# Causal masking in the attention stage moved from TensorE accumulation to VectorE (row maxima) and GpSimd (probabilities), with a new order for the maxima

A Trainium2 kernel in raw Bass, reviewed for correctness before it was run.

## The reference

~~~python
import numpy as np
import jax
import jax.numpy as jnp
def _softmax(x, axis=-1):
    return jax.nn.softmax(x, axis=axis)
def _gelu(x):
    return jax.nn.gelu(x, approximate=True)
def _silu(x):
    return jax.nn.silu(x)
def _sigmoid(x):
    return jax.nn.sigmoid(x)
def _layernorm(x, axis=-1, eps=1e-05):
    m = jnp.mean(x, axis=axis, keepdims=True)
    v = jnp.var(x, axis=axis, keepdims=True)
    return (x - m) / jnp.sqrt(v + eps)
def _scatter_add(tgt, idx, src, axis=0):
    return tgt.at[idx].add(src)
def _segment_sum(src, seg, n):
    return jax.ops.segment_sum(src, seg, n)
kernel_name = 'mk_hybrid_d1_jaxref_r8_36182b'
def setup_inputs(seed: int=0):
    np.random.seed(seed)
    _w = jnp.asarray
    def _L0_attn_a_setup():
        import jax, jax.numpy as jnp
        import numpy as np
        import math
        B, T, D = (2, 512, 128)
        H = 16
        HEAD_DIM = D // H
        CHUNK = 64
        def chunked_attention(q, k, v, chunk_size, scale):
            Bq, Hq, Tq, hd = q.shape
            S = k.shape[2]
            nc = Tq // chunk_size
            q_chunks = q.reshape(Bq, Hq, nc, chunk_size, hd).transpose(2, 0, 1, 3, 4)
            starts = jnp.arange(nc, dtype=jnp.int32) * chunk_size
            k_pos = jnp.arange(S)
            def body(carry, xs):
                qc, start = xs
                scores = jnp.einsum('bhqd,bhkd->bhqk', qc, k) * scale
                q_pos = start + jnp.arange(chunk_size)
                causal_mask = k_pos[None, :] > q_pos[:, None]
                scores = jnp.where(causal_mask[None, None], -jnp.inf, scores)
                m = jnp.max(scores, axis=-1, keepdims=True)
                m = jnp.where(jnp.isinf(m), jnp.zeros_like(m), m)
                p = jax.nn.softmax(scores - m, axis=-1)
                oc = jnp.einsum('bhqk,bhkd->bhqd', p, v)
                return (carry, oc)
            _, outs = jax.lax.scan(body, None, (q_chunks, starts))
            return outs.transpose(1, 2, 0, 3, 4).reshape(Bq, Hq, Tq, hd)
        key = jax.random.key(seed)
        ks = jax.random.split(key, 9)
        s = 1.0 / math.sqrt(D)
        return {'x': jax.random.normal(ks[0], (B, T, D), dtype=jnp.float32), 'Wq': jax.random.normal(ks[1], (D, D), dtype=jnp.float32) * s, 'bq': jax.random.normal(ks[2], (D,), dtype=jnp.float32) * 0.01, 'Wk': jax.random.normal(ks[3], (D, D), dtype=jnp.float32) * s, 'bk': jax.random.normal(ks[4], (D,), dtype=jnp.float32) * 0.01, 'Wv': jax.random.normal(ks[5], (D, D), dtype=jnp.float32) * s, 'bv': jax.random.normal(ks[6], (D,), dtype=jnp.float32) * 0.01, 'Wo': jax.random.normal(ks[7], (D, D), dtype=jnp.float32) * s, 'bo': jax.random.normal(ks[8], (D,), dtype=jnp.float32) * 0.01}
    _L0_attn_a_in = _L0_attn_a_setup()
    def _L0_attn_b_setup():
        import jax, jax.numpy as jnp
        import numpy as np
        LANES = 4
        EPS = 1e-08
        def _rms_norm(z):
            return z * jax.lax.rsqrt(jnp.mean(z * z, axis=-1, keepdims=True) + EPS)
        def _combine(left, right, W):
            B, T, C = left.shape
            hd = C // LANES
            q = left.reshape(B, T, LANES, hd)
            k = right.reshape(B, T, LANES, hd)
            v = ((left + right) @ W).reshape(B, T, LANES, hd)
            scores = jnp.einsum('btld,btmd->btlm', q, k) * hd ** (-0.5)
            att = jax.nn.softmax(scores, axis=-1)
            z = jnp.einsum('btlm,btmd->btld', att, v)
            denom = (1.0 + jnp.arange(LANES, dtype=z.dtype))[None, None, :, None]
            z = _rms_norm(z) / denom
            return left + z.reshape(B, T, C)
        def _pscan2(x, W, identity):
            B, T, C = x.shape
            d = 1
            while d < T:
                ident = jnp.broadcast_to(identity.astype(x.dtype), (B, d, C))
                shifted = jnp.concatenate([ident, x[:, :-d]], axis=1)
                x = _combine(shifted, x, W)
                d *= 2
            return x
        def _reference_tuple_inner(x, W_up, W_v, W_proj, identity, W_scan_raw):
            U, _, Vt = jnp.linalg.svd(W_scan_raw, full_matrices=False)
            W = U @ Vt
            q = x @ W_up.T
            v = x @ W_v.T
            q = _pscan2(q, W, identity)
            Y = q * v @ W_proj.T
            return (Y, q)
        key = jax.random.key(seed)
        ks = jax.random.split(key, 6)
        B, T, C = (4, 256, 128)
        s = 0.02
        x = jax.random.normal(ks[0], (B, T, C), dtype=jnp.float32)
        W_up = jax.random.normal(ks[1], (C, C), dtype=jnp.float32) * s
        W_v = jax.random.normal(ks[2], (C, C), dtype=jnp.float32) * s
        W_proj = jax.random.normal(ks[3], (C, C), dtype=jnp.float32) * s
        identity = jax.random.uniform(ks[4], (C,), dtype=jnp.float32)
        W_scan_raw = jax.random.normal(ks[5], (C, C), dtype=jnp.float32) * s
        return {'x': x, 'W_up': W_up, 'W_v': W_v, 'W_proj': W_proj, 'identity': identity, 'W_scan_raw': W_scan_raw}
    _L0_attn_b_in = _L0_attn_b_setup()
    def _L0_ffn_setup():
        import jax, jax.numpy as jnp
        import numpy as np
        key = jax.random.key(seed)
        k1, k2, k3, k4 = jax.random.split(key, 4)
        B, T, M = (4, 256, 128)
        E, F = (16, 512)
        x = jax.random.normal(k1, (B, T, M), dtype=jnp.float32) * 0.02
        Wg = jax.random.normal(k2, (M, E), dtype=jnp.float32) * 0.02
        w1 = jax.random.normal(k3, (E, M, F), dtype=jnp.float32) * 0.02
        w2 = jax.random.normal(k4, (E, F, M), dtype=jnp.float32) * 0.02
        return {'x': x, 'Wg': Wg, 'w1': w1, 'w2': w2}
    _L0_ffn_in = _L0_ffn_setup()
    _d = {'L0_attn_a_x': _L0_attn_a_in['x'], 'L0_attn_a_Wq': _L0_attn_a_in['Wq'], 'L0_attn_a_bq': _L0_attn_a_in['bq'], 'L0_attn_a_Wk': _L0_attn_a_in['Wk'], 'L0_attn_a_bk': _L0_attn_a_in['bk'], 'L0_attn_a_Wv': _L0_attn_a_in['Wv'], 'L0_attn_a_bv': _L0_attn_a_in['bv'], 'L0_attn_a_Wo': _L0_attn_a_in['Wo'], 'L0_attn_a_bo': _L0_attn_a_in['bo'], 'L0_attn_b_W_up': _L0_attn_b_in['W_up'], 'L0_attn_b_W_v': _L0_attn_b_in['W_v'], 'L0_attn_b_W_proj': _L0_attn_b_in['W_proj'], 'L0_attn_b_identity': _L0_attn_b_in['identity'], 'L0_attn_b_W_scan_raw': _L0_attn_b_in['W_scan_raw'], 'L0_ffn_Wg': _L0_ffn_in['Wg'], 'L0_ffn_w1': _L0_ffn_in['w1'], 'L0_ffn_w2': _L0_ffn_in['w2']}
    _x0 = _d['L0_attn_a_x']
    _d['L0_attn_a_x'] = jax.random.normal(jax.random.fold_in(jax.random.key(seed), 1), (2, 2048, 128), dtype=_x0.dtype)
    del _x0
    return _d
def reference(L0_attn_a_x, L0_attn_a_Wq, L0_attn_a_bq, L0_attn_a_Wk, L0_attn_a_bk, L0_attn_a_Wv, L0_attn_a_bv, L0_attn_a_Wo, L0_attn_a_bo, L0_attn_b_W_up, L0_attn_b_W_v, L0_attn_b_W_proj, L0_attn_b_identity, L0_attn_b_W_scan_raw, L0_ffn_Wg, L0_ffn_w1, L0_ffn_w2):
    def _L0_attn_a_ref(x, Wq, bq, Wk, bk, Wv, bv, Wo, bo):
        import jax, jax.numpy as jnp
        import numpy as np
        import math
        B, T, D = (2, 512, 128)
        H = 16
        HEAD_DIM = D // H
        CHUNK = 64
        def chunked_attention(q, k, v, chunk_size, scale):
            Bq, Hq, Tq, hd = q.shape
            S = k.shape[2]
            nc = Tq // chunk_size
            q_chunks = q.reshape(Bq, Hq, nc, chunk_size, hd).transpose(2, 0, 1, 3, 4)
            starts = jnp.arange(nc, dtype=jnp.int32) * chunk_size
            k_pos = jnp.arange(S)
            def body(carry, xs):
                qc, start = xs
                scores = jnp.einsum('bhqd,bhkd->bhqk', qc, k) * scale
                q_pos = start + jnp.arange(chunk_size)
                causal_mask = k_pos[None, :] > q_pos[:, None]
                scores = jnp.where(causal_mask[None, None], -jnp.inf, scores)
                m = jnp.max(scores, axis=-1, keepdims=True)
                m = jnp.where(jnp.isinf(m), jnp.zeros_like(m), m)
                p = jax.nn.softmax(scores - m, axis=-1)
                oc = jnp.einsum('bhqk,bhkd->bhqd', p, v)
                return (carry, oc)
            _, outs = jax.lax.scan(body, None, (q_chunks, starts))
            return outs.transpose(1, 2, 0, 3, 4).reshape(Bq, Hq, Tq, hd)
        Bx, Tx, Dx = x.shape
        scale = 1.0 / math.sqrt(HEAD_DIM)
        def proj(W, b):
            y = x @ W.T + b
            return y.reshape(Bx, Tx, H, HEAD_DIM).transpose(0, 2, 1, 3)
        q = proj(Wq, bq)
        k = proj(Wk, bk)
        v = proj(Wv, bv)
        out = chunked_attention(q, k, v, CHUNK, scale)
        out = out.transpose(0, 2, 1, 3).reshape(Bx, Tx, Dx)
        return out @ Wo.T + bo
    def _L0_attn_b_ref(x, W_up, W_v, W_proj, identity, W_scan_raw):
        import jax, jax.numpy as jnp
        import numpy as np
        LANES = 4
        EPS = 1e-08
        def _rms_norm(z):
            return z * jax.lax.rsqrt(jnp.mean(z * z, axis=-1, keepdims=True) + EPS)
        def _combine(left, right, W):
            B, T, C = left.shape
            hd = C // LANES
            q = left.reshape(B, T, LANES, hd)
            k = right.reshape(B, T, LANES, hd)
            v = ((left + right) @ W).reshape(B, T, LANES, hd)
            scores = jnp.einsum('btld,btmd->btlm', q, k) * hd ** (-0.5)
            att = jax.nn.softmax(scores, axis=-1)
            z = jnp.einsum('btlm,btmd->btld', att, v)
            denom = (1.0 + jnp.arange(LANES, dtype=z.dtype))[None, None, :, None]
            z = _rms_norm(z) / denom
            return left + z.reshape(B, T, C)
        def _pscan2(x, W, identity):
            B, T, C = x.shape
            d = 1
            while d < T:
                ident = jnp.broadcast_to(identity.astype(x.dtype), (B, d, C))
                shifted = jnp.concatenate([ident, x[:, :-d]], axis=1)
                x = _combine(shifted, x, W)
                d *= 2
            return x
        def _reference_tuple_inner(x, W_up, W_v, W_proj, identity, W_scan_raw):
            U, _, Vt = jnp.linalg.svd(W_scan_raw, full_matrices=False)
            W = U @ Vt
            q = x @ W_up.T
            v = x @ W_v.T
            q = _pscan2(q, W, identity)
            Y = q * v @ W_proj.T
            return (Y, q)
        return _reference_tuple_inner(x, W_up, W_v, W_proj, identity, W_scan_raw)[0]
    def _L0_ffn_ref(x, Wg, w1, w2):
        import jax, jax.numpy as jnp
        import numpy as np
        d = x.shape[-1]
        xr = x.reshape(-1, d)
        S = xr.shape[0]
        E = Wg.shape[1]
        C = (S + E - 1) // E
        gate = jax.nn.softmax(xr @ Wg, axis=-1)
        idx = jnp.argmax(gate, axis=1)
        gates_s = jnp.take_along_axis(gate, idx[:, None], axis=1)[:, 0]
        onehot = jax.nn.one_hot(idx, E, dtype=jnp.int32)
        loc = jnp.sum((jnp.cumsum(onehot, axis=0) - 1) * onehot, axis=1)
        valid = loc < C
        loc_pad = jnp.minimum(loc, C)
        dispatched = jnp.zeros((E, C + 1, d), dtype=x.dtype).at[idx, loc_pad].set(xr)
        dispatched = dispatched[:, :C]
        h = jax.nn.relu(jnp.einsum('ecm,emf->ecf', dispatched, w1))
        expert_out = jnp.einsum('ecf,efm->ecm', h, w2)
        gathered = expert_out[idx, jnp.minimum(loc, C - 1)]
        combined = gathered * (gates_s * valid.astype(x.dtype))[:, None]
        return combined.reshape(x.shape)
    x = L0_attn_a_x
    x = x + _L0_attn_a_ref(_layernorm(x, axis=-1), L0_attn_a_Wq, L0_attn_a_bq, L0_attn_a_Wk, L0_attn_a_bk, L0_attn_a_Wv, L0_attn_a_bv, L0_attn_a_Wo, L0_attn_a_bo)
    x = x + _L0_ffn_ref(_layernorm(x, axis=-1), L0_ffn_Wg, L0_ffn_w1, L0_ffn_w2)
    x = x + _L0_attn_b_ref(_layernorm(x, axis=-1), L0_attn_b_W_up, L0_attn_b_W_v, L0_attn_b_W_proj, L0_attn_b_identity, L0_attn_b_W_scan_raw)
    x = x + _L0_ffn_ref(_layernorm(x, axis=-1), L0_ffn_Wg, L0_ffn_w1, L0_ffn_w2)
    return x
_drawn_inputs = setup_inputs
def setup_inputs(seed=0):
    import zlib
    import numpy as np
    out = dict(_drawn_inputs(seed))
    spreads = {}
    factors = {'L0_attn_a_bq': 8.0,
     'L0_attn_a_bk': 8.0,
     'L0_attn_a_bv': 4.523,
     'L0_attn_a_bo': 4.973,
     'L0_ffn_Wg': 4.555,
     'L0_ffn_w1': 5.394,
     'L0_ffn_w2': 4.448}
    for name, (base, spread) in spreads.items():
        noise = np.random.default_rng([zlib.crc32(name.encode()), seed]).standard_normal(out[name].shape)
        drawn = base * np.exp(spread * noise) if base else spread * noise
        out[name] = jnp.asarray(drawn.astype(out[name].dtype))
    for name, factor in factors.items():
        out[name] = (out[name] * factor).astype(out[name].dtype)
    return out
~~~

## The kernel before

This version passed the check below.

Parts that the change does not touch are left out, as marked.

~~~python
import concourse.bass as bass
from concourse import mybir
from contextlib import ExitStack
fp32 = mybir.dt.float32
bf16 = mybir.dt.bfloat16
i32 = mybir.dt.int32
ALU = mybir.AluOpType
ACT = mybir.ActivationFunctionType
AX = mybir.AxisListType
P = 128
B, T, D = 2, 2048, 128
N = B * T
H = 16
HD = D // H
NT = N // P
EPS = 1e-5
MASKED = -1e30
LEAST = -3e38
NEWTON = (15 / 8, -10 / 8, 3 / 8)
class Steps:
    def __init__(self, engine, semaphore, base=0):
        self.engine, self.semaphore, self.base, self.n = engine, semaphore, base, 0
    def then(self, instruction):
        self.n += 1
        instruction.then_inc(self.semaphore, 1)
        self.engine.wait_ge(self.semaphore, self.base + self.n)
def stage_semaphores(nc, cx, prefix):
    taken = []
    cx.callback(nc.all_engine_barrier)
    cx.callback(nc.clear_and_free_semaphores, taken)
    def take(name):
        taken.append(nc.alloc_semaphore(name=prefix + name))
# ... lines 33 to 44 left out
def project(nc, c, x, Wq, bq, Wk, bk, Wv, bv, Wo, bo, Wscan, q_parts, k_parts):
    CH = 512
    NCH = N // CH
    TC = CH // P
    NB = NT // B
    with ExitStack() as cx:
        def sb(name, shape, dt=fp32):
            return cx.enter_context(nc.sbuf_tensor(name, shape, dt))
        def ps(name, shape=(P, CH)):
            return cx.enter_context(nc.psum_tensor(name, list(shape), fp32))
        sem = stage_semaphores(nc, cx, "project_")
        W_nat = sb("W_nat", [P, 4, D])
        W_T = sb("W_T", [P, 3, D])
# ... lines 58 to 100 left out
            sp.dma_start(bo_rows[:], bo.rearrange("(a d) -> a d", a=1).broadcast_to([P, D])).then_inc(b_loaded, 16)
            with sp.Fori(0, NCH // 2) as it:
                for u in range(2):
                    ch = it * 2 + u
                    sp.wait_ge(lo_done, ch * 2 + 2)
                    for a, dst in enumerate((q_parts, k_parts)):
                        sp.dma_start(dst.rearrange("a p t -> p a t")[:, :, bass.ds(ch * CH, CH)], parts[u][:, a, :, :])\
                          .then_inc(stored[u], 16)
            for u in range(2):
                sp.wait_ge(stored[u], 32 + 16 * NCH)
        @block.gpsimd
        def _(pool):
            for t, value in ((c.ident, 0.0), (c.ident_b, 0.0), (c.mask_b, 0.0), (c.mask_q, 0.0), (c.select, 0.0),
                             (ones, 1.0)):
                nc.gpsimd.memset(t[:], value).then_inc(made, 1)
            pool.wait_ge(made, 6)
            for m in (c.ident, c.ident_b):
                nc.gpsimd.affine_select(out=m[:], in_=m[:], compare_op=ALU.not_equal, fill=1.0, base=0,
                                        pattern=[[-1, P]], channel_multiplier=1).then_inc(made, 1)
            nc.gpsimd.affine_select(out=c.mask_b[:], in_=c.mask_b[:], compare_op=ALU.is_ge, fill=MASKED, base=0,
                                    pattern=[[-1, P]], channel_multiplier=1).then_inc(made, 1)
            nc.gpsimd.affine_select(out=c.mask_q[:], in_=c.mask_q[:], compare_op=ALU.is_ge, fill=MASKED, base=0,
                                    pattern=[[1, P]], channel_multiplier=-1).then_inc(made, 1)
            for g in range(4):
                pool.wait_ge(made, 10 + g)
                nc.gpsimd.affine_select(out=c.select[:], in_=c.select[:], compare_op=ALU.not_equal, fill=1.0,
                                        base=-32 * g, pattern=[[-1, HD + 1]], channel_multiplier=1).then_inc(made, 1)
            with pool.Fori(0, NCH // 2) as it:
                for u in range(2):
                    ch = it * 2 + u
                    pool.wait_ge(rstd_done, ch // (NCH // B) + 1)
                    sl = (slice(None), bass.ds(ch * TC, TC))
                    pool.wait_ge(xT_in_psum, ch + 1)
                    nc.gpsimd.tensor_tensor(centred[u][:], c.X[sl], mean[sl].unsqueeze(2).broadcast_to([P, TC, D]),
                                            ALU.subtract).then_inc(centred_done, 1)
                    pool.wait_ge(centred_done, ch + 1)
                    nc.gpsimd.tensor_tensor(xn[u][:], centred[u][:], rstd[sl].unsqueeze(2).broadcast_to([P, TC, D]),
                                            ALU.mult).then_inc(xn_ready, 1)
            pool.wait_ge(b_loaded, 64)
            pool.wait_ge(xn_ready, NCH)
            nc.gpsimd.tensor_tensor(c.X[:], c.X[:], bo_rows[:].unsqueeze(1).broadcast_to([P, NT, D]), ALU.add)\
              .then_inc(resid_done, 1)
            pool.wait_ge(resid_done, 1)
        @block.vector
        def _(dve):
            dve.sem_inc(v_done, 2)
            steps = Steps(dve, stat_steps)
            for b in range(B):
# ... lines 149 to 162 left out
            with dve.Fori(0, NCH // 2) as it:
                for u in range(2):
# ... lines 165 to 175 left out
                    nc.vector.tensor_tensor(c.V[:, :, bass.ds(ch, 1), :, :].rearrange("p h c i d -> p (c i) h d"),
                                            psV[u][:].rearrange("p (i h d) -> p i h d", i=TC, h=H),
                                            bv_rows[:].rearrange("p (h d) -> p h d", h=H).unsqueeze(1)
                                            .broadcast_to([P, TC, H, HD]), ALU.add).then_inc(v_done, 1)
            dve.wait_ge(norm_act, 2)
            nc.vector.reciprocal(norm[:, 2:3], norm[:, 1:2]).then_inc(norm_dve, 1)
# ... lines 182 to 187 left out
        def _(act):
            act.sem_inc(xT_copied, 2)
            act.sem_inc(full_done, 4)
            act.wait_ge(w_loaded, 80)
            nc.scalar.activation(squares[:], c.S_nat[:], ACT.Square, accum_out=norm[:, 0:1]).then_inc(norm_act, 1)
# ... lines 193 to 206 left out
                    for a in range(2):
                        act.wait_ge(qk_in_psum, ch * 2 + a + 1)
                        nc.scalar.activation(parts[u][:, a, 0, :], psQK[u][a][:], ACT.Identity,
                                             bias=bias_cols[:, a:a + 1])
                        nc.scalar.activation(full[u][:, a, :], psQK[u][a][:], ACT.Identity,
                                             bias=bias_cols[:, a:a + 1]).then_inc(full_done, 1)
        @block.tensor
        def _(pe):
            pe.sem_inc(xT_in_psum, 2)
            pe.sem_inc(v_in_psum, 2)
            for u in range(2):
                pe.sem_inc(stored[u], 32)
            pe.wait_ge(made, 8)
            pe.wait_ge(w_loaded, 80)
            for m in range(4):
                last = nc.tensor.transpose(psT[0][:, m * D:(m + 1) * D], W_nat[:, m, :], c.ident[:])
            last.then_inc(wT_in_psum, 1)
            pe.wait_ge(norm_act, 1)
            nc.tensor.matmul(psQK[0][0][:, 0:1], ones[:], norm[:, 0:1], start=True, stop=True).then_inc(norm_pe, 1)
            pe.wait_ge(norm_act, 2)
            pe.wait_ge(wT_copied, 2)
            with pe.Fori(0, NCH // 2) as it:
                for u in range(2):
                    ch = it * 2 + u
                    pe.wait_ge(xn_ready, ch + 1)
                    pe.wait_ge(xT_copied, ch + 1)
                    for i in range(TC):
                        last = nc.tensor.transpose(psT[u][:, i * P:(i + 1) * P], xn[u][:, i, :], c.ident[:])
                    last.then_inc(xT_in_psum, 1)
                    pe.wait_ge(xT_copied, ch + 3)
# ... lines 237 to 246 left out
            pe.wait_ge(xT_copied, NCH + 2)
            nc.tensor.transpose(psT[0][:, 0:D], c.S[:, 0, :], c.ident[:]).then_inc(norm_pe, 1)
def constants(nc, cx, c):
    def sb(name, shape, dt=fp32):
        return cx.enter_context(nc.sbuf_tensor(name, shape, dt))
    c.ident = sb("ident", [P, P])
    c.ident_b = sb("ident_b", [P, P], bf16)
    c.X = sb("X", [P, NT, D])
    c.S = sb("S_pair", [P, 2, D])
def attention_tensors(nc, cx, c):
    def sb(name, shape, dt=fp32):
        return cx.enter_context(nc.sbuf_tensor(name, shape, dt))
    c.mask_b = sb("mask_b", [P, P], bf16)
    c.mask_q = sb("mask_q", [P, P], bf16)
    c.select = sb("select", [P, HD + 1])
    c.V = sb("V", [P, H, 8, 4, HD])
    c.Wo_T = sb("Wo_T", [P, D])
    c.A_out = sb("A_out", [P, NT // B, B * H, HD])
    c.S_nat = sb("S_nat", [P, D])
def attend(nc, c, q_parts, k_parts, max_dram):
    NH = B * H
    NQ = T // P
    G = 4
    QW = T // G
    SCALE = HD ** -0.5
    R = 3
    ROWS = P
    MROW = P - 2
    STEPS = [(g, kt) for g in range(G) for kt in range(4 * g + 4)]
    NS = len(STEPS)
    NBATCH = NS // 4
    MIDDLE = 2
    GROUP_END = {g: sum(4 * f + 4 for f in range(g + 1)) // 4 - 1 for g in range(G)}
    MAXES = [(i, ck) for i in range(NQ) for ck in range(i // 4 + 1)]
    FIRST_MAXES = sum(i // 4 + 1 for i in range(NQ // 2))
    assert len(MAXES) == NS and FIRST_MAXES == 12
    with ExitStack() as cx:
        def sb(name, shape, dt=fp32):
            return cx.enter_context(nc.sbuf_tensor(name, shape, dt))
        def ps(name, shape=(P, 512), dt=fp32):
            return cx.enter_context(nc.psum_tensor(name, list(shape), dt))
        sem = stage_semaphores(nc, cx, "attend_")
        Q = [sb(f"Qs{r}", [ROWS, T], bf16) for r in range(R)]
        K = [sb(f"Ks{r}", [ROWS, T], bf16) for r in range(R)]
        Vp = [sb(f"Vp{r}", [P, NQ, 32]) for r in range(R)]
        probs = sb("probs", [P, 12, QW])
        probs0 = sb("probs0", [P, 4, QW])
        chunk_max = [sb(f"chunk_max{r}", [P, NQ, 4]) for r in range(R)]
        neg_max = [sb(f"neg_max{r}", [P, 2, NQ // 2]) for r in range(R)]
        neg_max_b = [sb(f"neg_max_b{r}", [P, 2, 2, NQ // 2], bf16) for r in range(R)]
        max_rows = [sb(f"max_rows{f}", [NQ, P], bf16) for f in range(2)]
        O_sb = [sb(f"O_sb{u}", [P, QW]) for u in range(2)]
        inv = sb("inv", [P, NQ])
        ones_row = sb("ones_row", [2, T], bf16)
        A = sb("A_newton", [P, D])
        A_b = sb("A_b", [P, D])
        Z = sb("Z_newton", [P, D])
        Y = sb("Y_newton", [P, D])
        a_ident = sb("a_ident", [P, D])
        b_tile = sb("b_tile", [P, D])
        ps_max = [ps(f"ps_max{u}") for u in range(R)]
        ps_s = [ps(f"ps_s{u}") for u in range(R)]
        ps_o = ps("ps_o")
        ps_misc = ps("ps_misc")
        comb3 = ps_misc[:, 0:16 * NQ].rearrange("p (i w) -> p i w", w=16)
        newton_ps = ps_misc[:, 256:512]
        rows_ps = ps_misc[0:NQ, 256:256 + P // 2].bitcast(bf16)
        stacks_loaded = [sem(f"stacks_loaded{r}") for r in range(R)]
        max_rows_loaded = [[sem(f"max_rows_loaded{r}{f}") for f in range(2)] for r in range(R)]
        max_rows_stored = [sem(f"max_rows_stored{f}") for f in range(2)]
        ones_loaded, made, v_staged = sem("ones_loaded"), sem("made_b"), sem("v_staged")
        max_scored, max_reduced = sem("max_scored"), sem("max_reduced")
        neg_max_steps = sem("neg_max_steps")
        rows_in_psum = sem("rows_in_psum")
        scored, exp_done, pv_done, o_copied = sem("scored"), sem("exp_done"), sem("pv_done"), sem("o_copied")
        combined, inv_done = sem("combined"), sem("inv_done")
        misc_read = sem("misc_read")
        newton_mm, newton_pool = sem("newton_mm"), sem("newton_pool")
        block = cx.enter_context(nc.Block())
        def sections(engine, section):
            section(-1, -1, 2, False, True)
            section(0, 0, 0, True, True)
            with engine.Fori(0, (NH - 2) // R) as it:
                for u in range(R):
                    section(it * R + (u + 1), it + (u + 1) // R, (u + 1) % R, True, True)
            section(NH - 1, (NH - 1) // R, (NH - 1) % R, True, False)
        def following(j, r):
            return (j + 1, 0) if r == R - 1 else (j, r + 1)
        def preceding(j, r):
            return (j - 1, R - 1) if r == 0 else (j, r - 1)
        def wait(engine, semaphore, value):
            if not isinstance(value, int) or value > 0:
                engine.wait_ge(semaphore, value)
        def reads(s, name, nxt=True):
            if not isinstance(s, int) or s > 0:
                order = ["rows1", "A", "comb", "Y", "rows0", "X", "end"]
                if not nxt:
                    order.remove("rows0")
                return s * 6 + order.index(name)
            return ["rows0 of head 0", "rows1", "A", "Y", "rows0", "X", "end"].index(name) if s == 0 else 0
        @block.sync
        def _(sp):
# ... lines 349 to 354 left out
            def place_max_rows(s, j, r, f):
                if f:
                    sp.wait_ge(misc_read, reads(s, "rows1") + 1)
                else:
                    sp.wait_ge(misc_read, reads(s - 1, "rows0") + 1)
                sp.dma_start(max_dram[f], max_rows[f][:])\
                  .then_inc(max_rows_stored[f], 16)
                sp.wait_ge(max_rows_stored[f], s * 16 + 16)
                sp.dma_start(Q[r][MROW:, f * T // 2:(f + 1) * T // 2],
                             max_dram[f].rearrange("(a i) q -> a (i q)", a=2)).then_inc(max_rows_loaded[r][f], 16)
            def section(s, j, r):
                place_max_rows(s, j, r, 1)
                if not isinstance(s, int) or s < NH - 2:
                    sp.wait_ge(scored, s * NS)
                    load(s + 2, *following(*following(j, r)))
                if not isinstance(s, int) or s < NH - 1:
                    place_max_rows(s + 1, *following(j, r), 0)
            sp.wait_ge(made, 14)
            load(0, 0, 0)
            load(1, 0, 1)
            for r in range(R):
                sp.dma_start(K[r][MROW:, :], ones_row[:]).then_inc(ones_loaded, 16)
            place_max_rows(0, 0, 0, 0)
            place_max_rows(0, 0, 0, 1)
# ... lines 379 to 386 left out
        def _(pool):
            n = 0
            for t, value in [(t, 0.0) for t in Vp] + [(t, LEAST) for t in chunk_max] + [(probs0, 0.0), (ones_row, 1.0)] \
                    + [(t, 0.0) for t in Q + K]:
                nc.gpsimd.memset(t[:], value).then_inc(made, 1)
                n += 1
            pool.wait_ge(made, n)
            for t in Vp:
                nc.gpsimd.memset(t[:, :, HD:HD + 1], 1.0).then_inc(made, 1)
            nc.gpsimd.memset(b_tile[:], NEWTON[1])
            nc.gpsimd.tensor_scalar(a_ident[:], c.ident[:], NEWTON[0], None, ALU.mult).then_inc(made, 1)
            pool.wait_ge(made, n + R + 1)
            def section(s, j, r, exp, nxt):
                if nxt:
                    h, b = (s + 1) % H, (s + 1) // H
                    wait(pool, pv_done, (s - 1) * NBATCH + 1)
                    nc.gpsimd.tensor_copy(Vp[(r + 1) % R][:, :, 0:HD], c.V[:, bass.ds(h, 1), bass.ds(b * 4, 4), :, :]
                                          .rearrange("p h c i d -> p (h c i) d")).then_inc(v_staged, 1)
                if exp:
                    pool.wait_ge(misc_read, reads(s, "A") + 1)
                    nc.gpsimd.tensor_tensor(A_b[:], A[:], b_tile[:], ALU.mult).then_inc(newton_pool, 1)
                    pool.wait_ge(newton_pool, s * 2 + 1)
                    nc.gpsimd.tensor_tensor(Z[:], A_b[:], a_ident[:], ALU.add).then_inc(newton_pool, 1)
            sections(pool, section)
        @block.vector
        def _(dve):
            dve.wait_ge(made, 18)
            def negate_maxima(s, r, f):
                half = neg_max_b[r][:, f]
                nc.vector.tensor_reduce(neg_max[r][:, f, :], chunk_max[r][:, f * NQ // 2:(f + 1) * NQ // 2, :],
                                        axis=AX.X, op=ALU.max, negate=True).then_inc(neg_max_steps, 1)
                dve.wait_ge(neg_max_steps, s * 6 + (3 * f + 1))
                nc.vector.tensor_copy(half[:, 0, :], neg_max[r][:, f, :]).then_inc(neg_max_steps, 1)
                dve.wait_ge(neg_max_steps, s * 6 + (3 * f + 2))
                nc.vector.tensor_tensor(half[:, 1, :], neg_max[r][:, f, :], half[:, 0, :], ALU.subtract)\
                  .then_inc(neg_max_steps, 1)
            def normalise(s):
                dve.wait_ge(combined, s * G)
                nc.vector.reciprocal(inv[:], comb3[:, :, HD]).then_inc(inv_done, 1)
                dve.wait_ge(inv_done, s)
                nc.vector.tensor_tensor(c.A_out[:, :, bass.ds(s - 1, 1), :].rearrange("p i s d -> p i (s d)"),
                                        comb3[:, :, 0:HD], inv[:].unsqueeze(2).broadcast_to([P, NQ, HD]), ALU.mult)\
                  .then_inc(misc_read, 1)
            def newton(s):
                dve.wait_ge(newton_mm, s * 3 + 2)
                dve.wait_ge(newton_pool, s * 2 + 2)
                nc.vector.scalar_tensor_tensor(out=Y[:], in0=newton_ps[:, 0:D], scalar=NEWTON[2], in1=Z[:],
                                               op0=ALU.mult, op1=ALU.add).then_inc(misc_read, 1)
            def section(s, j, r, exp, nxt):
                first = isinstance(s, int) and s <= 0
                r1 = (r + 1) % R
                for k, (i, ck) in enumerate(MAXES if nxt else []):
                    dve.wait_ge(max_scored, (s + 1) * NS + (k + 1))
                    scores, out = ps_max[(k + r1) % R], chunk_max[r1][:, i, ck:ck + 1]
                    w = QW if ck < i // 4 else (i % 4 + 1) * P
                    nc.vector.tensor_reduce(out, scores[:, 0:w], axis=AX.X, op=ALU.max).then_inc(max_reduced, 1)
                    if k == FIRST_MAXES - 1:
                        dve.wait_ge(max_reduced, (s + 1) * NS + (k + 1))
                        negate_maxima(s + 1, r1, 0)
                        if exp and not first:
                            normalise(s)
                    if k == 15 and exp:
                        newton(s)
                if nxt:
                    dve.wait_ge(max_reduced, (s + 1) * NS + NS)
                    negate_maxima(s + 1, r1, 1)
                else:
                    normalise(s)
                    newton(s)
            sections(dve, section)
            normalise(NH)
            dve.wait_ge(misc_read, reads(NH - 1, "end", False) + 1)
        @block.scalar
        def _(act):
# ... lines 461 to 465 left out
            def copy_group(s, g):
                batches = s * NBATCH + (GROUP_END[g] + 1)
                act.wait_ge(pv_done, batches)
                wait(act, combined, s * G + (g - 1))
                nc.scalar.activation(O_sb[g % 2][:], ps_o[:], ACT.Copy).then_inc(o_copied, 1)
            def section(s, j, r, exp, nxt):
                if not exp:
                    copy_rows(0, 0, 0, 0)
                    return
                first = isinstance(s, int) and s == 0
                for n in range(NBATCH):
                    wait(act, pv_done, s * NBATCH + (1 - NBATCH if n == 0 else n - 3 if n <= 3 else n - 2))
                    for q in range(4):
                        k = 4 * n + q
                        g, kt = STEPS[k]
                        q0 = max(0, kt - 4 * g) * P
                        dst = (probs0[:, q, q0:] if n == 0 else probs[:, n % 3 * 4 + q, q0:])
                        act.wait_ge(scored, s * NS + (k + 1))
                        nc.scalar.activation(dst, ps_s[(k + r) % R][:, q0:], ACT.Exp, scale=SCALE).then_inc(exp_done, 1)
                    if n == 0:
                        copy_rows(s, j, r, 1)
                        if not first:
                            copy_group(s - 1, G - 1)
                    if n == 1:
                        act.wait_ge(newton_mm, s * 3 + 1)
                        nc.scalar.activation(A[:], newton_ps[:, 0:D], ACT.Copy).then_inc(misc_read, 1)
                    for g in range(G - 1):
                        if n == GROUP_END[g] + 1:
                            copy_group(s, g)
                    if n == 4 and nxt:
                        copy_rows(s + 1, *following(j, r), 0)
                    if n == 6:
# ... lines 498 to 501 left out
            copy_group(NH - 1, G - 1)
        @block.tensor
        def _(pe):
            pe.wait_ge(made, 18)
            def score(s, j, r, k):
                g, kt = STEPS[k]
                q0 = max(0, kt - 4 * g) * P
                if k == 0:
                    pe.wait_ge(max_rows_loaded[r][0], j * 16 + 16)
                if k == 12:
                    pe.wait_ge(max_rows_loaded[r][1], j * 16 + 16)
                wait(pe, exp_done, s * NS + (k - 2))
                diagonal = kt >= 4 * g
                last = nc.tensor.matmul(ps_s[(k + r) % R][:, q0:], K[r][:, kt * P:(kt + 1) * P],
                                        Q[r][:, g * QW + q0:(g + 1) * QW], start=True, stop=not diagonal)
                if diagonal:
                    last = nc.tensor.matmul(ps_s[(k + r) % R][:, q0:q0 + P], c.mask_b[:], c.ident_b[:], start=False, stop=True)
                last.then_inc(scored, 1)
            def score_for_max(s, j, r, k):
                i, ck = MAXES[k]
                w = QW if ck < i // 4 else (i % 4 + 1) * P
                if k == 0:
                    pe.wait_ge(stacks_loaded[r], j * 192 + 192)
                wait(pe, max_reduced, s * NS + (k - 2))
                diagonal = ck == i // 4
                last = nc.tensor.matmul(ps_max[(k + r) % R][:, 0:w], Q[r][0:MROW, i * P:(i + 1) * P],
                                        K[r][0:MROW, ck * QW:ck * QW + w], start=True, stop=not diagonal)
                if diagonal:
                    last = nc.tensor.matmul(ps_max[(k + r) % R][:, w - P:w], c.mask_q[:], c.ident_b[:], start=False,
                                            stop=True)
                last.then_inc(max_scored, 1)
            def products(s, r, n):
                pe.wait_ge(exp_done, s * NS + 4 * (n + 1))
                if n == 0:
                    pe.wait_ge(v_staged, s + 1)
                g = STEPS[4 * n][0]
                if STEPS[4 * n][1] == 0:
                    wait(pe, o_copied, s * G + g)
                for q in range(4):
                    kt = STEPS[4 * n + q][1]
                    q0 = max(0, kt - 4 * g) * P if n else 0
                    src = probs[:, n % 3 * 4 + q, q0:] if n else probs0[:, q, :]
                    last = nc.tensor.matmul(ps_o[32 * q:32 * q + 32, q0:], Vp[r][:, kt, :], src,
                                            start=kt < 4, stop=kt >= 4 * g)
                last.then_inc(pv_done, 1)
            def combine(s, g):
                pe.wait_ge(o_copied, s * G + (g + 1))
                for t in range(4):
                    last = nc.tensor.matmul(comb3[:, 4 * g + t, 0:HD + 1], O_sb[g % 2][:, t * P:(t + 1) * P], c.select[:],
                                            start=True, stop=True)
                last.then_inc(combined, 1)
            def turn_rows(s, r, f):
                pe.wait_ge(neg_max_steps, s * 6 + 3 * (f + 1))
                nc.tensor.transpose(rows_ps, neg_max_b[r][:, f].rearrange("p a i -> p (a i)"), c.ident_b[:])\
                  .then_inc(rows_in_psum, 1)
            def between(s, j, r, n, exp, nxt):
                first = isinstance(s, int) and s == 0
                j1, r1 = following(j, r)
                def misc(name):
                    wait(pe, misc_read, reads(s, name, nxt))
                if not exp:
                    if n == 4:
                        turn_rows(0, 0, 0)
                    return
                if n == 0:
                    misc("rows1")
                    turn_rows(s, r, 1)
                    if not first:
                        products(s - 1, (r - 1) % R, NBATCH - 1)
                else:
                    products(s, r, n - 1)
                if n == 1:
                    misc("A")
                    nc.tensor.matmul(newton_ps[:, 0:D], c.S[:, 0, :], c.S[:, 0, :], start=True, stop=True)\
                      .then_inc(newton_mm, 1)
                if n == 2 and not first:
                    misc("comb")
                    combine(s - 1, G - 1)
# ... lines 580 to 609 left out
def project_out(nc, c):
    TC = 4
    NCH = NT // TC
    with ExitStack() as cx:
        sem = stage_semaphores(nc, cx, "project_out_")
        aT = [cx.enter_context(nc.sbuf_tensor(f"aT{u}", [P, TC * P], fp32)) for u in range(2)]
        psT = [cx.enter_context(nc.psum_tensor(f"ps_aT{u}", [P, TC * P], fp32)) for u in range(2)]
        psY = [cx.enter_context(nc.psum_tensor(f"ps_y{u}", [P, TC * D], fp32)) for u in range(2)]
# ... lines 618 to 648 left out
        def _(dve):
            for ch in range(NCH):
                dve.wait_ge(y_in_psum, ch + 1)
                x = c.X[:, ch * TC:(ch + 1) * TC, :].rearrange("p i d -> p (i d)")
                nc.vector.tensor_tensor(x, psY[ch % 2][:], x, ALU.add).then_inc(y_done, 1)
            dve.wait_ge(y_done, NCH)
E_ = 16
F = 512
CAP = (N + E_ - 1) // E_
ROW = D + 2
RANK_STEP, ONEHOT_STEP = 9, 10
def moe(nc, c, name, Wg, w1, w2, dispatched, routed):
    J = NT
    TC = 4
    NCH = J // TC
    S2 = CAP // P
    FT = F // P
    with ExitStack() as cx:
        def sb(n, shape, dt=fp32):
            return cx.enter_context(nc.sbuf_tensor(f"{name}_{n}", shape, dt))
        def ps(n, shape):
            return cx.enter_context(nc.psum_tensor(f"{name}_{n}", shape, fp32))
        sem = stage_semaphores(nc, cx, f"{name}_")
        X = c.X
# ... lines 673 to 736 left out
        def _(pool):
# ... lines 738 to 751 left out
            nc.gpsimd.affine_select(out=up_to[:], in_=up_to[:], compare_op=ALU.is_ge, fill=0.0, base=0,
                                    pattern=[[1, P]], channel_multiplier=-1).then_inc(made, 1)
            with pool.Fori(0, NCH // 2) as it:
                for u in range(2):
# ... lines 756 to 773 left out
        def _(dve):
# ... lines 775 to 821 left out
            nc.vector.tensor_copy(rows[:, :, D], token[:])
            dve.wait_ge(exp_done, 1)
            steps.then(nc.vector.tensor_reduce(total, work[:], axis=AX.X, op=ALU.add))
            nc.vector.reciprocal(rows[:, :, D + 1], total).then_inc(slots_ready, 1)
            for e in range(E_):
# ... lines 827 to 832 left out
                nc.vector.tensor_scalar(hT[u][:, FT // 2:, :].rearrange("p f s -> p (f s)"), psH[u][:, F:], 0.0, None,
                                        ALU.max).then_inc(h_dve, 1)
                dve.wait_ge(y_in_psum, e + 1)
                for s in range(S2):
# ... lines 837 to 839 left out
        def _(act):
# ... lines 841 to 853 left out
            act.wait_ge(steps_done, RANK_STEP)
            nc.scalar.activation(work[:], expd[:], ACT.Exp).then_inc(exp_done, 1)
            def copy_rows(e):
                act.wait_ge(d_in_psum, e + 1)
# ... lines 858 to 940 left out
LANES = 4
W_LANE = D // LANES
SC = 4
CW = N // SC // P
SHIFTS = [1 << k for k in range(T.bit_length() - 1)]
PAD = SHIFTS[-1]
RMS_EPS = 1e-8
def scan_tensors(nc, cx, c):
    def sb(name, shape, dt=fp32):
        return cx.enter_context(nc.sbuf_tensor(name, shape, dt))
# ... lines 951 to 962 left out
def scan_inputs(nc, c, routed, W_up, W_v, W_proj, identity, scanned):
    with ExitStack() as cx:
        def sb(name, shape, dt=fp32):
            return cx.enter_context(nc.sbuf_tensor(name, shape, dt))
        def ps(name):
            return cx.enter_context(nc.psum_tensor(name, [P, CW * P], fp32))
        sem = stage_semaphores(nc, cx, "scan_inputs_")
        W_nat = sb("Wb_nat", [P, 3, D])
        W_T = sb("Wb_T", [P, 2, D])
# ... lines 972 to 985 left out
        def _(sp):
# ... lines 987 to 997 left out
            for ch in range(SC):
                sp.wait_ge(q_copied, ch + 1)
                sp.dma_start(padded_rows(scanned[0], ch), c.q[:, ch]).then_inc(q_stored, 16)
            sp.wait_ge(padded, 16 * B * len(scanned))
            sp.wait_ge(q_stored, 16 * SC)
        @block.gpsimd
        def _(pool):
            for ch in range(SC):
                pool.wait_ge(loaded[ch], 16)
                nc.gpsimd.tensor_tensor(c.X2[:, ch], c.X2[:, ch], c.L[ch][:], ALU.add).then_inc(summed, 1)
        @block.vector
        def _(dve):
# ... lines 1010 to 1069 left out
def scan(nc, c, scanned):
    LA, LW, CE = LANES, W_LANE, CW * D
    NS = len(SHIFTS)
    G = NS * SC
    ROWS = CW * LA
    HEAD = 7
    with ExitStack() as cx:
        def sb(name, shape, dt=fp32):
            return cx.enter_context(nc.sbuf_tensor(name, shape, dt))
        def ps(name):
            return cx.enter_context(nc.psum_tensor(name, [P, CE], fp32))
# ... lines 1081 to 1108 left out
        def chunks(engine, section, lag):
# ... lines 1110 to 1114 left out
            for k in range(lag):
                section(G + k, NS, k, False)
        def wait(engine, semaphore, value):
            if not isinstance(value, int) or value > 0:
                engine.wait_ge(semaphore, value)
        def reached(g, lag):
            return not isinstance(g, int) or 0 <= g - lag < G
# ... lines 1122 to 1165 left out
        def _(dve):
            dve.wait_ge(made, LA + 1)
            def section(g, s, ch, head):
# ... lines 1169 to 1181 left out
                if reached(g, 1):
                    dve.wait_ge(squared, g)
                    nc.vector.tensor_reduce(ss[:], squares[:], axis=AX.X, op=ALU.add).then_inc(ss_done, 1)
                if head:
                    dve.wait_ge(exp_done, g + 1)
                    steps.then(nc.vector.tensor_reduce(total[:], expd[:], axis=AX.X, op=ALU.add))
                    steps.then(nc.vector.reciprocal(share[:], total[:]))
# ... lines 1189 to 1211 left out
        def _(act):
            act.preload_act_table_set("natural_log_exp_and_others")
            act.wait_ge(made, LA + 1)
            def section(g, s, ch, head):
# ... lines 1216 to 1220 left out
                if reached(g, 1):
                    act.wait_ge(head_steps, (g - 1) * HEAD + 4)
                    nc.scalar.activation(expd[:], shifted[:], ACT.Exp, scale=W_LANE ** -0.5).then_inc(exp_done, 1)
                if head:
                    act.wait_ge(u_in_psum, g + 1)
                    wait(act, v_in_psum, g - 1)
                    nc.scalar.activation(c.UT[u][:], psU[:], ACT.Copy).then_inc(uT_copied, 1)
                if reached(g, 2):
                    act.wait_ge(ss_done, g - 1)
                    nc.scalar.activation(log_ms[:], ss[:], ACT.Ln, bias=eps[:], scale=1.0 / W_LANE).then_inc(rs_log, 1)
                    act.wait_ge(rs_log, g - 1)
                    nc.scalar.activation(rs[:], log_ms[:], ACT.Exp, scale=-0.5).then_inc(rs_done, 1)
                if head:
                    act.wait_ge(v_in_psum, g + 1)
# ... lines 1235 to 1268 left out
def scan_outputs(nc, c):
    with ExitStack() as cx:
        def ps(name):
            return cx.enter_context(nc.psum_tensor(name, [P, CW * P], fp32))
# ... lines 1273 to 1308 left out
        def _(dve):
            for ch in range(SC):
                dve.wait_ge(y_in_psum, ch + 1)
                nc.vector.tensor_tensor(c.X2[:, ch].rearrange("p j d -> p (j d)"), psY[ch % 2][:],
                                        c.X2[:, ch].rearrange("p j d -> p (j d)"), ALU.add).then_inc(y_done, 1)
            dve.wait_ge(y_done, SC)
def final_sum(nc, c, routed, out):
    with ExitStack() as cx:
        r_sb = [cx.enter_context(nc.sbuf_tensor(f"r_last{ch}", [P, CW, D], fp32)) for ch in range(SC)]
# ... lines 1318 to 1330 left out
        def _(dve):
            for ch in range(SC):
                dve.wait_ge(loaded[ch], 16)
                nc.vector.tensor_tensor(r_sb[ch][:], c.X[:, ch * CW:(ch + 1) * CW, :], r_sb[ch][:], ALU.add)                  .then_inc(summed, 1)
def hybrid_layer(nc, x, Wq, bq, Wk, bk, Wv, bv, Wo, bo, W_up, W_v, W_proj, identity, W_scan_raw, Wg, w1, w2, out):
    q_parts = nc.dram_tensor("q_parts", [3, P, N], bf16).ap()
    k_parts = nc.dram_tensor("k_parts", [3, P, N], bf16).ap()
    max_dram = nc.dram_tensor("max_rows_dram", [2, NT // B, P], bf16).ap()
    dispatched = [nc.dram_tensor(f"dispatched{k}", [2 * N, ROW], fp32).ap() for k in range(2)]
    routed = [nc.dram_tensor(f"routed{k}", [2 * N, D], fp32).ap() for k in range(2)]
    scanned = [nc.dram_tensor(f"scanned{k}", [B * (PAD + T), D], fp32).ap() for k in range(2)]
# ... lines 1342 to 1359 left out
_INS = ["L0_attn_a_x", "L0_attn_a_Wq", "L0_attn_a_bq", "L0_attn_a_Wk", "L0_attn_a_bk", "L0_attn_a_Wv", "L0_attn_a_bv",
        "L0_attn_a_Wo", "L0_attn_a_bo", "L0_attn_b_W_up", "L0_attn_b_W_v", "L0_attn_b_W_proj", "L0_attn_b_identity",
        "L0_attn_b_W_scan_raw", "L0_ffn_Wg", "L0_ffn_w1", "L0_ffn_w2"]
def kernel(**inputs):
# ... lines 1364 to 1369 left out
    for name in _INS:
# ... lines 1371 to 1374 left out
        args.append(nc.dram_tensor(f"in_{name}_dram", a.shape, _mybir.dt.from_np(a.dtype), kind="ExternalInput").ap())
    out = nc.dram_tensor("out_0_dram", (N, D), fp32, kind="ExternalOutput").ap()
# ... lines 1377 to 1380 left out
~~~

## The change

The attention stage used to add the causal mask on TensorE, with a second accumulating matmul on every diagonal block. This version drops those matmuls. The row-maximum pass adds an fp32 mask and takes the maximum in one VectorE instruction, while the probability pass lets Exp run unmasked and GpSimd then zeroes the future keys of each diagonal block. The maxima are reordered so that wide and narrow reductions mix, with the first half of the query tiles still finished after twelve steps.

~~~diff
--- before.py
+++ after.py
@@ -109,21 +109,19 @@
             for u in range(2):
                 sp.wait_ge(stored[u], 32 + 16 * NCH)
         @block.gpsimd
         def _(pool):
-            for t, value in ((c.ident, 0.0), (c.ident_b, 0.0), (c.mask_b, 0.0), (c.mask_q, 0.0), (c.select, 0.0),
+            for t, value in ((c.ident, 0.0), (c.ident_b, 0.0), (c.mask, 0.0), (c.select, 0.0),
                              (ones, 1.0)):
                 nc.gpsimd.memset(t[:], value).then_inc(made, 1)
-            pool.wait_ge(made, 6)
+            pool.wait_ge(made, 5)
             for m in (c.ident, c.ident_b):
                 nc.gpsimd.affine_select(out=m[:], in_=m[:], compare_op=ALU.not_equal, fill=1.0, base=0,
                                         pattern=[[-1, P]], channel_multiplier=1).then_inc(made, 1)
-            nc.gpsimd.affine_select(out=c.mask_b[:], in_=c.mask_b[:], compare_op=ALU.is_ge, fill=MASKED, base=0,
-                                    pattern=[[-1, P]], channel_multiplier=1).then_inc(made, 1)
-            nc.gpsimd.affine_select(out=c.mask_q[:], in_=c.mask_q[:], compare_op=ALU.is_ge, fill=MASKED, base=0,
-                                    pattern=[[1, P]], channel_multiplier=-1).then_inc(made, 1)
+            nc.gpsimd.affine_select(out=c.mask[:, 3 * P:], in_=c.mask[:, 3 * P:], compare_op=ALU.is_ge,
+                                    fill=MASKED, base=0, pattern=[[-1, P]], channel_multiplier=1).then_inc(made, 1)
             for g in range(4):
-                pool.wait_ge(made, 10 + g)
+                pool.wait_ge(made, 8 + g)
                 nc.gpsimd.affine_select(out=c.select[:], in_=c.select[:], compare_op=ALU.not_equal, fill=1.0,
                                         base=-32 * g, pattern=[[-1, HD + 1]], channel_multiplier=1).then_inc(made, 1)
             with pool.Fori(0, NCH // 2) as it:
                 for u in range(2):
@@ -215,9 +213,9 @@
             pe.sem_inc(xT_in_psum, 2)
             pe.sem_inc(v_in_psum, 2)
             for u in range(2):
                 pe.sem_inc(stored[u], 32)
-            pe.wait_ge(made, 8)
+            pe.wait_ge(made, 7)
             pe.wait_ge(w_loaded, 80)
             for m in range(4):
                 last = nc.tensor.transpose(psT[0][:, m * D:(m + 1) * D], W_nat[:, m, :], c.ident[:])
             last.then_inc(wT_in_psum, 1)
@@ -255,10 +253,9 @@
     c.S = sb("S_pair", [P, 2, D])
 def attention_tensors(nc, cx, c):
     def sb(name, shape, dt=fp32):
         return cx.enter_context(nc.sbuf_tensor(name, shape, dt))
-    c.mask_b = sb("mask_b", [P, P], bf16)
-    c.mask_q = sb("mask_q", [P, P], bf16)
+    c.mask = sb("mask", [P, 4 * P])
     c.select = sb("select", [P, HD + 1])
     c.V = sb("V", [P, H, 8, 4, HD])
     c.Wo_T = sb("Wo_T", [P, D])
     c.A_out = sb("A_out", [P, NT // B, B * H, HD])
@@ -276,11 +273,13 @@
     NS = len(STEPS)
     NBATCH = NS // 4
     MIDDLE = 2
     GROUP_END = {g: sum(4 * f + 4 for f in range(g + 1)) // 4 - 1 for g in range(G)}
-    MAXES = [(i, ck) for i in range(NQ) for ck in range(i // 4 + 1)]
-    FIRST_MAXES = sum(i // 4 + 1 for i in range(NQ // 2))
-    assert len(MAXES) == NS and FIRST_MAXES == 12
+    MAXES = [(i, ck) for i in range(4) for i, ck in ((i + 4, 0), (i, 0))]
+    MAXES += [(i, 1) for i in range(7, 3, -1)]
+    MAXES += [(i, ck) for i in range(NQ - 1, 7, -1) for ck in range(i // 4 + 1)]
+    FIRST_MAXES = 12
+    assert len(set(MAXES)) == NS and all(i < NQ // 2 for i, ck in MAXES[:FIRST_MAXES])
     with ExitStack() as cx:
         def sb(name, shape, dt=fp32):
             return cx.enter_context(nc.sbuf_tensor(name, shape, dt))
         def ps(name, shape=(P, 512), dt=fp32):
@@ -318,9 +317,10 @@
         max_scored, max_reduced = sem("max_scored"), sem("max_reduced")
         neg_max_steps = sem("neg_max_steps")
         rows_in_psum = sem("rows_in_psum")
         scored, exp_done, pv_done, o_copied = sem("scored"), sem("exp_done"), sem("pv_done"), sem("o_copied")
-        combined, inv_done = sem("combined"), sem("inv_done")
+        combined, inv_done, masked = sem("combined"), sem("inv_done"), sem("masked")
+        masks_begun, diagonals = sem("masks_begun"), sem("diagonals")
         misc_read = sem("misc_read")
         newton_mm, newton_pool = sem("newton_mm"), sem("newton_pool")
         block = cx.enter_context(nc.Block())
         def sections(engine, section):
@@ -395,19 +395,30 @@
                 nc.gpsimd.memset(t[:, :, HD:HD + 1], 1.0).then_inc(made, 1)
             nc.gpsimd.memset(b_tile[:], NEWTON[1])
             nc.gpsimd.tensor_scalar(a_ident[:], c.ident[:], NEWTON[0], None, ALU.mult).then_inc(made, 1)
             pool.wait_ge(made, n + R + 1)
+            def mask_probs(s, g):
+                n = GROUP_END[g]
+                for q in range(4):
+                    pool.wait_ge(exp_done, s * NS + (4 * n + q + 1))
+                    block = (probs[:, n % 3 * 4 + q, q * P:(q + 1) * P] if n else probs0[:, q, q * P:(q + 1) * P])
+                    pool.sem_inc(masks_begun, 1)
+                    nc.gpsimd.affine_select(out=block, in_=block, compare_op=ALU.is_ge, fill=0.0, base=0,
+                                            pattern=[[1, P]], channel_multiplier=-1).then_inc(masked, 1)
             def section(s, j, r, exp, nxt):
                 if nxt:
                     h, b = (s + 1) % H, (s + 1) // H
                     wait(pool, pv_done, (s - 1) * NBATCH + 1)
                     nc.gpsimd.tensor_copy(Vp[(r + 1) % R][:, :, 0:HD], c.V[:, bass.ds(h, 1), bass.ds(b * 4, 4), :, :]
                                           .rearrange("p h c i d -> p (h c i) d")).then_inc(v_staged, 1)
                 if exp:
+                    mask_probs(s, 0)
                     pool.wait_ge(misc_read, reads(s, "A") + 1)
                     nc.gpsimd.tensor_tensor(A_b[:], A[:], b_tile[:], ALU.mult).then_inc(newton_pool, 1)
                     pool.wait_ge(newton_pool, s * 2 + 1)
                     nc.gpsimd.tensor_tensor(Z[:], A_b[:], a_ident[:], ALU.add).then_inc(newton_pool, 1)
+                    for g in range(1, G):
+                        mask_probs(s, g)
             sections(pool, section)
         @block.vector
         def _(dve):
             dve.wait_ge(made, 18)
@@ -437,10 +448,16 @@
                 r1 = (r + 1) % R
                 for k, (i, ck) in enumerate(MAXES if nxt else []):
                     dve.wait_ge(max_scored, (s + 1) * NS + (k + 1))
                     scores, out = ps_max[(k + r1) % R], chunk_max[r1][:, i, ck:ck + 1]
-                    w = QW if ck < i // 4 else (i % 4 + 1) * P
-                    nc.vector.tensor_reduce(out, scores[:, 0:w], axis=AX.X, op=ALU.max).then_inc(max_reduced, 1)
+                    if ck < i // 4:
+                        nc.vector.tensor_reduce(out, scores[:], axis=AX.X, op=ALU.max).then_inc(max_reduced, 1)
+                    else:
+                        w = (i % 4 + 1) * P
+                        dve.sem_inc(diagonals, 1)
+                        nc.vector.tensor_tensor_reduce(out=scores[:, 0:w], in0=scores[:, 0:w], in1=c.mask[:, 4 * P - w:],
+                                                       scale=1.0, scalar=LEAST, op0=ALU.add, op1=ALU.max,
+                                                       accum_out=out).then_inc(max_reduced, 1)
                     if k == FIRST_MAXES - 1:
                         dve.wait_ge(max_reduced, (s + 1) * NS + (k + 1))
                         negate_maxima(s + 1, r1, 0)
                         if exp and not first:
@@ -510,29 +527,23 @@
                     pe.wait_ge(max_rows_loaded[r][0], j * 16 + 16)
                 if k == 12:
                     pe.wait_ge(max_rows_loaded[r][1], j * 16 + 16)
                 wait(pe, exp_done, s * NS + (k - 2))
-                diagonal = kt >= 4 * g
-                last = nc.tensor.matmul(ps_s[(k + r) % R][:, q0:], K[r][:, kt * P:(kt + 1) * P],
-                                        Q[r][:, g * QW + q0:(g + 1) * QW], start=True, stop=not diagonal)
-                if diagonal:
-                    last = nc.tensor.matmul(ps_s[(k + r) % R][:, q0:q0 + P], c.mask_b[:], c.ident_b[:], start=False, stop=True)
-                last.then_inc(scored, 1)
+                nc.tensor.matmul(ps_s[(k + r) % R][:, q0:], K[r][:, kt * P:(kt + 1) * P],
+                                 Q[r][:, g * QW + q0:(g + 1) * QW], start=True, stop=True).then_inc(scored, 1)
             def score_for_max(s, j, r, k):
                 i, ck = MAXES[k]
                 w = QW if ck < i // 4 else (i % 4 + 1) * P
                 if k == 0:
                     pe.wait_ge(stacks_loaded[r], j * 192 + 192)
                 wait(pe, max_reduced, s * NS + (k - 2))
-                diagonal = ck == i // 4
-                last = nc.tensor.matmul(ps_max[(k + r) % R][:, 0:w], Q[r][0:MROW, i * P:(i + 1) * P],
-                                        K[r][0:MROW, ck * QW:ck * QW + w], start=True, stop=not diagonal)
-                if diagonal:
-                    last = nc.tensor.matmul(ps_max[(k + r) % R][:, w - P:w], c.mask_q[:], c.ident_b[:], start=False,
-                                            stop=True)
-                last.then_inc(max_scored, 1)
+                nc.tensor.matmul(ps_max[(k + r) % R][:, 0:w], Q[r][0:MROW, i * P:(i + 1) * P],
+                                 K[r][0:MROW, ck * QW:ck * QW + w], start=True, stop=True).then_inc(max_scored, 1)
             def products(s, r, n):
-                pe.wait_ge(exp_done, s * NS + 4 * (n + 1))
+                if n in GROUP_END.values():
+                    pe.wait_ge(masked, s * 4 * G + 4 * (STEPS[4 * n][0] + 1))
+                else:
+                    pe.wait_ge(exp_done, s * NS + 4 * (n + 1))
                 if n == 0:
                     pe.wait_ge(v_staged, s + 1)
                 g = STEPS[4 * n][0]
                 if STEPS[4 * n][1] == 0:
~~~

## The check

The check is the build for the chip, then a run in the instruction-level simulator with its race detector on. The run must end, and the outputs must be finite and agree with the reference within bounds. The ways it can end:

A. it passes
B. a data race: two accesses to the same memory (SBUF, PSUM or DRAM) that nothing orders, a PSUM bank conflict among them
C. a semaphore race: a wait that different increments can meet, or an increment or clear that is not ordered with a wait and can change what the wait sees
D. deadlock or hang: instructions wait on each other for ever, whether the build finds the cycle, the simulator stops, or the run times out
E. NaN or inf turns up in an output or on the way
F. wrong values: finite, but they differ from the reference by more than the check allows
G. a read of memory that was never written or still holds another tile's data, or an access out of bounds
H. the build refuses the kernel: no space, an operand or instruction that the hardware rules do not allow, or a check of the builder such as low-precision accumulation
I. the chip stops the program with an error

## The review, before the run

**Probability blocks (`probs`, `probs0`).** ScalarE writes a block, GpSimd rewrites it in place, and TensorE reads it.
- `GROUP_END` is {0:0, 1:2, 2:5, 3:9}. Batch n of group g holds `kt = 4g..4g+3`, so slot q has `q0 = q*P`. The masked columns `q*P:(q+1)*P` are the diagonal block.
- Partitions are keys and columns are queries. `pattern=[[1, P]], channel_multiplier=-1` keeps query ≥ key, which is correct.
- GpSimd waits `exp_done, s * NS + (4 * n + q + 1)` for each q, so it follows the Exp of that block.
- `masked` rises 16 per head, and `products` waits `s * 4 * G + 4 * (g + 1)`: 4, 8, 12, 16. The last mask of a group follows all four Exps, so the parts outside the triangle are ordered too.
- Reuse: ScalarE rewrites a slot only after `pv_done` for its old batch. Batch 1 needs s*10−2 (old batch 7), batch 3 needs s*10, batch 4 needs s*10+2. Each of those products came after its mask, so the chain through GpSimd is closed.

**Deadlock.** GpSimd now runs Vp copy, mask 0, Newton, masks 1 to 3.
- `products(s, r, 0)` precedes the first Newton matmul in `between` at n = 1. It needs only mask 0, which sits before the `misc_read` wait.
- ScalarE copies A after batch 1. That needs the Newton matmul, which does not need mask 1.
- Mask 1 is needed by `between` at n = 3, after A. Mask 3 of head s−1 is needed by `between(s)` at n = 0, when all of that head's Exps can be done.
- The Vp copy waits for batch 0 of head s−1, issued long before. No cycle appears. Section −1 masks nothing, so the count starts at zero for head 0.

**Maxima.**
- The inner tuple is evaluated with the outer `i`, giving (4,0),(0,0),…,(7,0),(3,0), then (7,1)..(4,1). That is 12 entries, all with i < 8.
- The tail adds 4·4 + 4·3 = 28, for 40 in all, equal to `NS`. `negate_maxima(…, 0)` after k = 11 sees every chunk of the first half.
- The diagonal width is `w = (i % 4 + 1) * P`. `c.mask[:, 4 * P - w:]` puts the triangle on the last P columns, and p − j ≥ 0 keeps key ≤ query.
- The in-place write goes to a `ps_max` bank that TensorE rewrites only after `max_reduced` k−2. Bank rotation is unbroken across heads, since 40 mod 3 is 1 and r rises by 1.
- Only one tensor input is in PSUM, and the output there is fp32. The Trainium skill's PSUM page allows both.
- The accumulator starts at `LEAST`, and a masked score of about −1e30 cannot win. `chunk_max` is read after a `max_reduced` wait.

**`made` in the projection.** There are 5 memsets, 2 identities (7), one mask (8) and 4 selects (12). The waits 5, 7 and 8+g match. In `attend`, `made` is a separate semaphore and still reaches 14, then 18.

**`masks_begun`, `diagonals`.** Each is incremented 512 times and nothing waits on it. Each increment stands between a wait and the instruction that needs it. The engine's queue stays in order, so the wait still holds that instruction back.

**Numerics.** Exp now sees future keys above the causal maximum. With HD = 8 and normalised x, scaled scores stay near ±10, so Exp reaches about e^20, far below fp32 overflow. The select replaces those values with 0 rather than multiplying, so nothing leaks. `probs0` left of `q0` keeps its memset zeros.

**Space and names.** `c.mask` costs 2 KiB per partition against 512 B before. Summing the visible tensors of the stage gives roughly 130 KiB, well under 208. The local `block` and `n` in `mask_probs` do not touch the outer ones.

**Least trusted place.** `tensor_tensor_reduce` with a PSUM output in place, an SBUF accumulator and a dynamic loop around it: it must be accepted by the build, and `scalar` must be the starting value of the maximum. No other visible line of the kernel uses this instruction.

Chances: A 0.81, B 0.04, C 0.02, D 0.03, E 0.01, F 0.03, G 0.01, H 0.04, I 0.01.

Forecast: A

## The result

The version passed the check.

## Why

The run decides that it passes. The code shown explains most of why.

**Masked probabilities.** Three engines now touch a diagonal block. GpSimd follows ScalarE through `pool.wait_ge(exp_done, s * NS + (4 * n + q + 1))`. TensorE follows GpSimd through `pe.wait_ge(masked, s * 4 * G + 4 * (STEPS[4 * n][0] + 1))`.

The diagonal batches are 0, 2, 5 and 9, and each adds 4 to `masked`. So 4, 8, 12 and 16 per head match exactly.

ScalarE reuses a slot only after `pv_done` of its old batch. For batch 3 that is 10s, which covers diagonal batch 9 of the head before. For batches 5 and 8 it is 10s + 3 and 10s + 6, which cover diagonal batches 2 and 5. For batch 0 it is 10s − 9, which covers batch 0 of the head before. Those products waited for their masks, so the chain includes GpSimd. Had `products` kept the `exp_done` wait for diagonal batches, nothing would have ordered TensorE's read with the in-place select (not run).

**Order on GpSimd.** In code order, `mask_probs(s, 0)` stands before the wait for A, and masks 1 to 3 stand after Z. Mask 0 needs only the Exps of batch 0. ScalarE copies A after the Exps of batch 1, so mask 0 asks for nothing later than the Newton step.

With all four masks before the Newton step, GpSimd would hold Z back until the head's last Exps. VectorE waits for Z after maximum 15, in `dve.wait_ge(newton_pool, s * 2 + 2)`. TensorE's maximum with k = 19 needs 17 reductions of that head. Whether that closes a cycle depends on how TensorE interleaves maxima and scores, which is left out above (not run).

**Maxima.** TensorE and VectorE take tile, width and bank from the same `MAXES` and `(k + r) % R`. VectorE's in-place write lands in the bank it reads, before it raises `max_reduced`. TensorE waits for that count before it reuses the bank.

Exactly 12 pairs have a query tile below 8, and since `MAXES` has 40 entries, the assertion forces the first 12 to be distinct pairs of that kind. Hence `negate_maxima(s + 1, r1, 0)` reads finished values.

**The mask tile.** It is written in the projection stage. `pool.wait_ge(made, 8 + g)` with g = 0 covers its select: five memsets, two identities, one mask. `cx.callback(nc.all_engine_barrier)` then separates the stages. In `c.mask[:, 4 * P - w:]` the triangle always falls on the last 128 of w columns.

**Numbers.** Exp now sees future keys, whose exponents may be positive. The select replaces those results with 0.0, so they reach neither the weighted sum nor the ones column `Vp[..., HD:HD + 1]`. Exp's argument would have to reach about 88 to overflow fp32.

**Not settled.** The subtracted maximum cancels when `normalise` divides by the sum. A somewhat wrong maximum could therefore still pass (not run). That the VectorE mask and the `LEAST` start give the exact causal maximum rests on reading the code, not on the check. No run shows what the extra `masks_begun` and `diagonals` increments are for.

## On a chip

The skill page on VectorE limits its hang rule to an earlier instruction with two SBUF tensor inputs in different quadrants; by the code, the new reduce has one input in PSUM and the mask in SBUF, so it is not such an instruction. The ScalarE page reports measured `exp` errors of up to 165 ULP for inputs in [1, 2), and nothing shown says whether the simulator reproduces them. Nothing shown covers `affine_select` or `tensor_tensor_reduce` on hardware, nor the speed of the new split.

## The review in hindsight

The forecast was right. The deciding step was tracing the diagonal blocks from `exp_done` through `masked` to `pv_done` with counts per head, and then checking that GpSimd's new queue order asks for nothing later than the Newton step. The place it trusted least, `tensor_tensor_reduce` into PSUM, was accepted by the build and ran clean.

Four gaps are real. Of the slot reuses the review listed, only that of batch 3 follows a masked batch (9); batches 7 and 1 have no mask, and the reuses after diagonal batches 0, 2 and 5 were not traced. The review checked the counts of `made` but did not say what orders the write of `c.mask` with its reads in the next stage; the wait for 8 and the stage barrier do. It gave "scaled scores stay near ±10" without deriving it. "No cycle appears" leaned partly on TensorE's interleaving of scores and maxima, in lines left out above.

It also treated the starting value of the maximum as a risk to the result, though a moderate error in the shift cancels in the normalisation; only one large enough to make Exp overflow or the sum vanish would show.

## What to carry to other kernels

When an engine is inserted between a producer and a consumer, move the consumer's wait to the new engine's semaphore, check that the increments it counts follow every producer write the consumer reads, and check that the buffer's reuse wait follows from that consumer. Then reread the new engine's whole queue in order, because each added wait also delays everything behind it. When a mask moves after Exp, replace the unwanted values rather than scale them, and bound what Exp sees. A softmax output check says little about the exactness of the subtracted maximum.
